# A change to a kernel

A Trainium2 kernel in Tile for eight cores. Each change is traced through the code before it is run; then its result is given, and at the end why.

## The inputs

From the reference program:

~~~python
kernel_name = 'mk_xattn_seq_d1_seqx_r4_e1c75d'
_drawn_inputs = setup_float32
def setup_float32(seed: int=0):
    np.random.seed(seed)
    _w = jnp.asarray
    def _rec_inputs():
        import jax
        import jax.numpy as jnp
        _rk = jax.random.key(0)
        x = -0.0002928 + 1 * jax.random.normal(jax.random.fold_in(_rk, 1), (128, 128, 256), jnp.float32)
        _lenS = 128 - jax.random.randint(jax.random.fold_in(_rk, 7), (128,), 0, max(1, 128 // 4) + 1, jnp.int32)
        _lenS2 = 128 - jax.random.randint(jax.random.fold_in(_rk, 8), (128,), 0, max(1, 128 // 4) + 1, jnp.int32)
        _ctx_1024P = jax.random.normal(jax.random.fold_in(_rk, 11), (128, 16, 256), jnp.float32)
        _ctx_1024c = jax.random.dirichlet(jax.random.fold_in(_rk, 511), 0.3 * jnp.ones((16,), jnp.float32), (128, 128))
        _ctx_1024t = jnp.einsum('bsk,bkd->bsd', _ctx_1024c, _ctx_1024P)
        _ctx_1024t = _ctx_1024t * jax.lax.rsqrt(jnp.mean(jnp.square(_ctx_1024t)) + 1e-12) * 0.953939
        ctx_1024 = -1.39393e-06 + 0.999914 * (_ctx_1024t + 0.3 * jax.random.normal(jax.random.fold_in(_rk, 611), (128, 128, 256), jnp.float32))
        return (x, ctx_1024)
    x, ctx_1024 = _rec_inputs()
    def _L0_xattn_setup():
        import jax, jax.numpy as jnp
        import numpy as np
        B, S, H, N_HEAD = (2, 512, 256, 16)
        NEG = float(-2 ** 32 + 1)
        EPS = 1e-08
        key = jax.random.key(0)
        ks = jax.random.split(key, 11)
        sc = 0.02
        return {'queries': jax.random.normal(ks[0], (B, S, H), dtype=jnp.float32), 'keys': jax.random.normal(ks[1], (B, S, H), dtype=jnp.float32), 'values': jax.random.normal(ks[2], (B, S, H), dtype=jnp.float32), 'Wq': jax.random.normal(ks[3], (H, H), dtype=jnp.float32) * sc, 'bq': jax.random.normal(ks[4], (H,), dtype=jnp.float32) * sc, 'Wk': jax.random.normal(ks[5], (H, H), dtype=jnp.float32) * sc, 'bk': jax.random.normal(ks[6], (H,), dtype=jnp.float32) * sc, 'Wv': jax.random.normal(ks[7], (H, H), dtype=jnp.float32) * sc, 'bv': jax.random.normal(ks[8], (H,), dtype=jnp.float32) * sc, 'Wo': jax.random.normal(ks[9], (H, H), dtype=jnp.float32) * sc, 'bo': jax.random.normal(ks[10], (H,), dtype=jnp.float32) * sc}
    _L0_xattn_all = _L0_xattn_setup()
    _L0_xattn_in = {k: v for k, v in _L0_xattn_all.items() if k in ('Wq', 'bq', 'Wk', 'bk', 'Wv', 'bv', 'Wo', 'bo')}
    del _L0_xattn_all
    return {'x': x, 'ctx_1024': ctx_1024, 'L0_xattn_Wq': _L0_xattn_in['Wq'], 'L0_xattn_bq': _L0_xattn_in['bq'], 'L0_xattn_Wk': _L0_xattn_in['Wk'], 'L0_xattn_bk': _L0_xattn_in['bk'], 'L0_xattn_Wv': _L0_xattn_in['Wv'], 'L0_xattn_bv': _L0_xattn_in['bv'], 'L0_xattn_Wo': _L0_xattn_in['Wo'], 'L0_xattn_bo': _L0_xattn_in['bo']}
def setup_float32(seed=0):
    import zlib
    import numpy as np
    out = dict(_drawn_inputs(seed))
    spreads = {}
    factors = {'ctx_1024': 3.093,
     'L0_xattn_Wq': 8.0,
     'L0_xattn_bq': 8.0,
     'L0_xattn_Wk': 8.0,
     'L0_xattn_bk': 49.5,
     'L0_xattn_Wv': 3.049,
     'L0_xattn_bv': 21.733,
     'L0_xattn_bo': 4.191}
    for name, (base, spread) in spreads.items():
        noise = np.random.default_rng([zlib.crc32(name.encode()), seed]).standard_normal(out[name].shape)
        drawn = base * np.exp(spread * noise) if base else spread * noise
        out[name] = jnp.asarray(drawn.astype(out[name].dtype))
    for name, factor in factors.items():
        out[name] = (out[name] * factor).astype(out[name].dtype)
    return out
def setup_inputs():
    return {k: jnp.asarray(v).astype(jnp.bfloat16) for k, v in setup_float32(0).items()}
~~~

## The kernel

This version passes the check below.

~~~python
import contextlib
from concourse import bass, mybir
from concourse.libnrt import (
    PhysicalAddress,
    get_dma_mask_from_physical,
    logical_to_physical_core_id,
)
from concourse.masks import make_identity
F32 = mybir.dt.float32
BF16 = mybir.dt.bfloat16
U32 = mybir.dt.uint32
ACT = mybir.ActivationFunctionType
ALU = mybir.AluOpType
NB = 16
NF = NB * 256 + 2
C0 = 72.0
NEG = -2.0 ** 32
RLO, RHI = 1e-35, 1e34
KS = 2.0 ** -103
PIECES = [(2 * i, 2 * i + 2) for i in range(7)] + [(14, 15), (15, 16)]
def input_shard_spec():
    return {}
def kernel(tc, ins, outs):
    nc = tc.nc
    x, ctx = ins["x"], ins["ctx_1024"]
    out = outs[0]
    with contextlib.ExitStack() as es, contextlib.ExitStack() as fast:
        cst = es.enter_context(tc.sbuf_pool(name="cst", bufs=1))
        big = es.enter_context(tc.sbuf_pool(name="big", bufs=1))
        wk = es.enter_context(tc.sbuf_pool(name="wk", bufs=2))
        wp = es.enter_context(tc.sbuf_pool(name="wp", bufs=8))
        pS = fast.enter_context(tc.psum_pool(name="pS", bufs=2))
        pR = fast.enter_context(tc.psum_pool(name="pR", bufs=2))
        pO = fast.enter_context(tc.psum_pool(name="pO", bufs=2))
        xs = big.tile([128, NB, 256], BF16, name="xs")
        cs = big.tile([128, NB, 256], BF16, name="cs")
        res = big.tile([128, NF], BF16, name="res")
        gat = big.tile([128, 7, NF], BF16, name="gat")
        nc.gpsimd.memset(gat[:, :, NB * 256:NF], 0.0)
        W = {n: cst.tile([128, 2, 256], BF16, name="w" + n) for n in ("Wk", "Wq", "Wv", "Wo")}
        def loadw(eng, n):
            eng.dma_start(out=W[n][:], in_=ins["L0_xattn_" + n].rearrange("(c p) f -> p c f", p=128))
        bcol = cst.tile([128, 3, 2], BF16, name="bcol")
        def loadb(eng, i, n):
            eng.dma_start(out=bcol[:, i, :], in_=ins["L0_xattn_" + n].rearrange("(c p) -> p c", p=128), allow_slow_non_contiguous=True)
        def loadx(rank, b0, b1):
            src = slice(rank * NB + b0, rank * NB + b1)
            nc.sync.dma_start(out=cs[:, b0:b1, :], in_=ctx[src].rearrange("b p f -> p b f"))
            nc.sync.dma_start(out=xs[:, b0:b1, :], in_=x[src].rearrange("b p f -> p b f"))
        bor = cst.tile([1, 257], BF16, name="bor")
        nc.vector.memset(bor[:, 256:257], 0.0)
        nbv = cst.tile([128, 256], BF16, name="nbv")
        for arm in tc.SwitchCoreId([mybir.EngineType.SP, mybir.EngineType.Activation], n=256):
            rank = arm.logical % 8
            loadw(nc.scalar, "Wk")
            loadx(rank, 0, 2)
            loadw(nc.scalar, "Wq")
            loadb(nc.sync, 1, "bk")
            loadb(nc.sync, 0, "bq")
            loadw(nc.scalar, "Wo")
            loadb(nc.scalar, 2, "bv")
            nc.scalar.dma_start(out=bor[:, 0:256], in_=ins["L0_xattn_bo"][None, :])
            loadx(rank, 2, 4)
            loadw(nc.sync, "Wv")
            nc.sync.dma_start(out=nbv[:], in_=ins["L0_xattn_bv"][None, :].broadcast_to([128, 256]))
            for b0 in (4, 8, 12):
                loadx(rank, b0, b0 + 4)
        wo = W["Wo"]
        mbias = cst.tile([128, 1], F32, name="mbias")
        nc.vector.memset(mbias[:], -C0)
        warm = cst.tile([128, 1], F32, name="warm")
        nc.scalar.activation(warm[:], mbias[:], ACT.Exp)
        zero = cst.tile([128, 512], BF16, name="zero")
        nc.vector.memset(zero[:].bitcast(U32), 0)
        ident = cst.tile([128, 128], BF16, name="ident")
        make_identity(nc, ident[:])
        par = cst.tile([128, 2], F32, name="par")
        hm = cst.tile([128, 8, 16], F32, name="hm")
        nc.gpsimd.memset(hm[:], 0.0)
        nc.gpsimd.affine_select(hm[:], hm[:], pattern=[[16, 8], [1, 16]], compare_op=ALU.not_equal, fill=1.0, base=0, channel_multiplier=-1)
        nc.vector.tensor_reduce(par[:], hm[:].rearrange("p (m s) i -> p s m i", s=2), axis=mybir.AxisListType.XY, op=ALU.add)
        Vx = []
        for i in range(3):
            v = cst.tile([128, 2, 16, 17], BF16, name=f"vx{i}")
            nc.gpsimd.memset(v[:, :, :, 16:17], 1.0)
            Vx.append(v)
        half = cst.tile([128, 4], F32, name="half")
        nc.gpsimd.memset(half[:], 0.5)
        one = cst.tile([128, 1], BF16, name="one")
        nc.gpsimd.memset(one[:], KS)
        fl = cst.tile([128, 4], F32, name="fl")
        bad = cst.tile([1, 1], mybir.dt.int32, name="bad")
        e1 = cst.tile([128, 1], BF16, name="e1")
        nc.gpsimd.memset(e1[:], 1.0)
        bqf = cst.tile([128, 2], F32, name="bqf")
        nbk = cst.tile([128, 2], BF16, name="nbk")
        Rall = cst.tile([128, 16, 17], F32, name="Rall")
        bY = cst.tile([128, 257], BF16, name="bY")
        e2 = cst.tile([128, 128], BF16, name="e2")
        nc.gpsimd.memset(bY[:], 0.0)
        nc.gpsimd.memset(e2[:], 0.0)
        nc.gpsimd.memset(e2[0:1], 1.0)
        nc.gpsimd.memset(e2[32:33], 1.0)
        bf = cst.tile([1, 257], F32, name="bf")
        bh = cst.tile([1, 257], F32, name="bh")
        def biasprep():
            pb = pR.tile([128, 512], F32, name="rot")
            for c in range(2):
                nc.tensor.matmul(pb[0:1, 0:256], lhsT=bcol[:, 2, c:c + 1], rhs=wo[:, c, :], start=c == 0, stop=c == 1)
            for c in range(2):
                nc.tensor.matmul(pb[0:1, 256:257], lhsT=bcol[:, 1, c:c + 1], rhs=one[:], start=c == 0, stop=c == 1)
            nc.vector.tensor_tensor(bf[:], pb[0:1, 0:257], bor[:], op=ALU.add)
            nc.vector.tensor_copy(bY[0:1, :], bf[:])
        def biaslow():
            nc.vector.tensor_tensor(bh[:], bf[:], bY[0:1, :], op=ALU.subtract)
            nc.vector.tensor_copy(bY[32:33, :], bh[:])
        T, KT, QT, Qz, P, S, ps, On, OT, po, rrs, mvs, sds, st6s = ({} for _ in range(14))
        def warm_pe(n):
            for i in range(n):
                w = pO.tile([128, 512], F32, name="po")
                nc.tensor.matmul(w[:, 0:256], lhsT=zero[:, 0:128], rhs=zero[:, 0:256], start=True, stop=True)
        def t_first(i, s):
            pt = pR.tile([128, 2, 2, 256], BF16, name="rot")
            for b in range(2):
                for c in range(2):
                    nc.tensor.transpose(pt[:, i, c, b * 128:(b + 1) * 128], s[:, b, c * 128:(c + 1) * 128], ident[:])
            nc.vector.tensor_copy(T[0][:, i].bitcast(U32), pt[:, i].bitcast(U32))
        def t_pe(p):
            ps["T", p] = pt = pR.tile([128, 2, 2, 256], BF16, name="rot")
            for i, s in enumerate((cs, xs)):
                for b in range(2):
                    for c in range(2):
                        nc.tensor.transpose(pt[:, i, c, b * 128:(b + 1) * 128], s[:, 2 * p + b, c * 128:(c + 1) * 128], ident[:])
        def t_copy(p):
            T[p] = t = wk.tile([128, 2, 2, 256], BF16, name="T", bufs=4)
            nc.vector.tensor_copy(t[:].bitcast(U32), ps.pop(("T", p))[:].bitcast(U32))
        def proj(p, i, w):
            ps[w, p] = a = pR.tile([128, 2, 256], F32, name="rot")
            for oc in range(2):
                oo = slice(oc * 128, (oc + 1) * 128)
                for ic in range(2):
                    nc.tensor.matmul(a[:, oc, :], lhsT=W[w][:, ic, oo], rhs=T[p][:, i, ic, :], start=ic == 0, stop=ic == 1)
        def k_pe(p):
            proj(p, 0, "Wk")
        def k_evac(p):
            a = ps.pop(("Wk", p))
            KT[p] = wk.tile([128, 2, 256], BF16, name="KT", bufs=4)
            nc.vector.tensor_tensor(KT[p][:], a[:], nbk[:].rearrange("p (c o) -> p c o", o=1).to_broadcast([128, 2, 256]), op=ALU.max)
        def q_pe(p):
            proj(p, 1, "Wq")
        def q_relu(p):
            a = ps.pop(("Wq", p))
            QT[p] = wk.tile([128, 2, 256], BF16, name="QT")
            for oc in range(2):
                nc.scalar.activation(QT[p][:, oc, :], a[:, oc, :], ACT.Relu, bias=bqf[:, oc:oc + 1])
        def q_z(p):
            Qz[p] = wk.tile([128, 2, 2, 256], BF16, name="Qz", bufs=4)
            for s in range(2):
                nc.vector.tensor_scalar(Qz[p][:, s], QT[p][:], par[:, s:s + 1], None, op0=ALU.mult)
        def v_pe(p):
            ps["Wv", p] = a = pR.tile([128, 2, 256], F32, name="rot")
            for b in range(2):
                tb = slice(b * 128, (b + 1) * 128)
                for ic in range(2):
                    nc.tensor.matmul(a[:, b, :], lhsT=T[p][:, 0, ic, tb], rhs=W["Wv"][:, ic, :], start=ic == 0, stop=ic == 1)
        def v_evac(p):
            a = ps.pop(("Wv", p))
            nb = nbv[:].rearrange("p (h d) -> p h d", d=16)[:, None, :, :].to_broadcast([128, 2, 16, 16])
            nc.vector.tensor_tensor(Vx[p % 3][:, :, :, 0:16], a[:].rearrange("p b (h d) -> p b h d", d=16), nb, op=ALU.max)
        def s_pe(e):
            B, hf = e // 2, e % 2
            p, tb = B // 2, slice((B % 2) * 128, (B % 2 + 1) * 128)
            S[e] = s_ = pS.tile([128, 2, 2, 2, 128], F32, name="st")
            for oc in range(2):
                for jj in range(2):
                    j = hf * 2 + jj
                    pr = slice(32 * j, 32 * j + 32)
                    nc.tensor.matmul(s_[:, jj, oc], lhsT=KT[p][pr, oc, tb], rhs=Qz[p][pr, :, oc, tb], start=True, stop=True)
        def exp(e):
            P[e] = p = wp.tile([128, 2, 2, 2, 128], BF16, name="P")
            nc.scalar.activation(p[:], S.pop(e)[:], ACT.Exp, bias=mbias[:], scale=0.25)
            pm = p[:].rearrange("p j o s q -> p (j o s) q")
            nc.gpsimd.affine_select(pm, pm, pattern=[[0, 8], [1, 128]], compare_op=ALU.is_ge, fill=0.0, base=0, channel_multiplier=-1)
        def pv_pe(B):
            p, b = B // 2, B % 2
            po[B] = o = pO.tile([128, 512], F32, name="po")
            nc.tensor.matmul(o[:, 272:273], lhsT=e2[:], rhs=bY[:, 256:257], start=True, stop=False)
            for c in range(2):
                nc.tensor.matmul(o[:, 272:273], lhsT=KT[p][:, c, b * 128:(b + 1) * 128], rhs=one[:], start=False, stop=c == 1)
            for hf in range(2):
                for oc in range(2):
                    for jj in range(2):
                        for s in range(2):
                            h = oc * 8 + (hf * 2 + jj) * 2 + s
                            nc.tensor.matmul(o[:, h:h + 257:16], lhsT=P[2 * B + hf][:, jj, oc, s, :], rhs=Vx[p % 3][:, b, h, :], start=True, stop=True)
        def o_recip(B):
            nc.vector.reciprocal(Rall[:, B], po[B][:, 256:273])
        def o_norm(B):
            On[B] = wk.tile([128, 16, 16], BF16, name="On")
            nc.vector.tensor_tensor(On[B][:], po[B][:, 0:256].rearrange("p (d h) -> p h d", h=16),
                                    Rall[:, B, 0:16].rearrange("p (h o) -> p h o", o=1).to_broadcast([128, 16, 16]), op=ALU.mult)
        def o_tr(B):
            pt = po[B][:, 288:416].bitcast(BF16).rearrange("p (c q) -> p c q", c=2)
            ob = On[B][:].rearrange("p h d -> p (h d)")
            for c in range(2):
                nc.tensor.transpose(pt[:, c, :], ob[:, c * 128:(c + 1) * 128], ident[:])
        def o_copy(B):
            OT[B] = wk.tile([128, 2, 128], BF16, name="OT")
            nc.scalar.copy(OT[B][:], po[B][:, 288:416].bitcast(BF16).rearrange("p (c q) -> p c q", c=2))
        def y_pe(B):
            nc.tensor.matmul(po[B][:, 0:256], lhsT=e2[:], rhs=bY[:, 0:256], start=True, stop=False)
            for c in range(2):
                nc.tensor.matmul(po[B][:, 0:256], lhsT=OT[B][:, c, :], rhs=wo[:, c, :], start=False, stop=c == 1)
        def resid(B):
            rrs[B] = wk.tile([128, 256], BF16, name="rr", bufs=6)
            nc.vector.scalar_tensor_tensor(rrs[B][:], po.pop(B)[:, 0:256], 0.0, xs[:, B, :], op0=ALU.max, op1=ALU.add)
        def stats(B):
            if B % 2 == 0:
                mvs[B // 2] = wk.tile([128, 2, 2], F32, name="mv", bufs=4)
            st6s[B] = wk.tile([128, 6], F32, name="st6")
            nc.vector.bn_stats(st6s[B][:], rrs[B][:])
        def aggr(B):
            nc.vector.bn_aggr(mvs[B // 2][:, B % 2, :], st6s[B][:])
        def pow_(p, b0=0, b1=2):
            if b0 == 0:
                sds[p] = wk.tile([128, 2], F32, name="sd")
            nc.gpsimd.tensor_tensor(sds[p][:, b0:b1], mvs[p][:, b0:b1, 1], half[:, b0:b1], op=ALU.pow)
        def sd_eps(p, b0=0, b1=2):
            sd = sds[p]
            nc.vector.tensor_scalar(sd[:, b0:b1], sd[:, b0:b1], (256.0 / 255.0) ** 0.5, 1e-8, op0=ALU.mult, op1=ALU.add)
        def sd_inv(p, b0=0, b1=2):
            nc.vector.reciprocal(sds[p][:, b0:b1], sds[p][:, b0:b1])
        def norm(p, b0=0, b1=2):
            for b in range(b0, b1):
                nc.vector.tensor_scalar(res[:, (2 * p + b) * 256:(2 * p + b + 1) * 256], rrs[2 * p + b][:], mvs[p][:, b, 0:1], sds[p][:, b:b + 1], op0=ALU.subtract, op1=ALU.mult)
        def piece(end):
            for pi, (b0, b1) in enumerate(PIECES):
                if b1 == end:
                    send(tc, cc, pi, b0, b1, gat, res, out)
        def do(f, i, n, *more):
            if 0 <= i < n:
                f(i, *more)
        ENG = mybir.EngineType
        with (tc.collective(replica_groups=[list(range(8))], shared_outs=[gat[:]], sems=len(PIECES)) as cc,
              tc.manual_schedule(engines={ENG.PE, ENG.Activation, ENG.DVE, ENG.Pool})):
            T[0] = wk.tile([128, 2, 2, 256], BF16, name="T", bufs=4)
            warm_pe(8)
            t_first(0, cs)
            warm_pe(2)
            t_first(1, xs)
            warm_pe(1)
            nc.vector.tensor_scalar(nbk[:], bcol[:, 1, :], -1.0, None, op0=ALU.mult)
            nc.vector.tensor_copy(bqf[:], bcol[:, 0, :])
            k_pe(0)
            q_pe(0)
            q_relu(0)
            k_evac(0)
            biasprep()
            warm_pe(4)
            q_z(0)
            biaslow()
            s_pe(0)
            s_pe(1)
            nc.vector.tensor_scalar(nbv[:], nbv[:], -1.0, None, op0=ALU.mult)
            exp(0)
            t_pe(1)
            t_copy(1)
            k_pe(1)
            k_evac(1)
            exp(1)
            s_pe(2)
            q_pe(1)
            exp(2)
            q_relu(1)
            v_pe(0)
            v_evac(0)
            s_pe(3)
            q_z(1)
            exp(3)
            t_pe(2)
            t_copy(2)
            s_pe(4)
            v_pe(1)
            v_evac(1)
            pv_pe(0)
            k_pe(2)
            k_evac(2)
            q_pe(2)
            last = 7
            for p in range(1, 8):
                e = 4 * p
                do(exp, e, 32)
                do(q_relu, p + 1, 8)
                do(s_pe, e + 1, 32)
                do(t_pe, p + 2, 8)
                do(sd_eps, p - 3, last)
                do(o_recip, 2 * p - 2, 16)
                do(sd_inv, p - 3, last)
                do(o_norm, 2 * p - 2, 16)
                do(stats, 2 * p - 4, 16)
                do(o_tr, 2 * p - 2, 16)
                do(norm, p - 3, last)
                do(aggr, 2 * p - 4, 16)
                do(y_pe, 2 * p - 3, 16)
                do(exp, e + 1, 32)
                do(o_copy, 2 * p - 2, 16)
                do(s_pe, e + 2, 32)
                do(t_copy, p + 2, 8)
                do(v_pe, p + 1, 8)
                do(pv_pe, 2 * p - 1, 16)
                do(q_z, p + 1, 8)
                do(resid, 2 * p - 3, 16)
                do(v_evac, p + 1, 8)
                if 0 <= p - 3 < last:
                    piece(2 * p - 4)
                do(exp, e + 2, 32)
                do(s_pe, e + 3, 32)
                do(k_pe, p + 2, 8)
                do(o_recip, 2 * p - 1, 16)
                do(stats, 2 * p - 3, 16)
                do(o_norm, 2 * p - 1, 16)
                do(aggr, 2 * p - 3, 16)
                do(y_pe, 2 * p - 2, 16)
                do(o_tr, 2 * p - 1, 16)
                if p < 7:
                    do(pow_, p - 2, last)
                do(exp, e + 3, 32)
                do(o_copy, 2 * p - 1, 16)
                do(s_pe, e + 4, 32)
                do(q_pe, p + 2, 8)
                if p == 7:
                    y_pe(13)
                    pow_(5)
                do(pv_pe, 2 * p, 16)
                do(k_evac, p + 2, 8)
                do(resid, 2 * p - 2, 16)
            resid(13)
            o_recip(14)
            sd_eps(5)
            o_norm(14)
            sd_inv(5)
            o_tr(14)
            o_copy(14)
            norm(5)
            piece(12)
            stats(12)
            stats(13)
            aggr(12)
            aggr(13)
            pow_(6)
            pv_pe(15)
            y_pe(14)
            resid(14)
            o_recip(15)
            sd_eps(6)
            o_norm(15)
            sd_inv(6)
            o_tr(15)
            o_copy(15)
            norm(6)
            piece(14)
            stats(14)
            aggr(14)
            pow_(7, 0, 1)
            nc.vector.tensor_reduce(fl[:, 0:1], Rall[:], axis=mybir.AxisListType.XY, op=ALU.min)
            y_pe(15)
            resid(15)
            sd_eps(7, 0, 1)
            stats(15)
            sd_inv(7, 0, 1)
            aggr(15)
            pow_(7, 1, 2)
            norm(7, 0, 1)
            piece(15)
            nc.vector.tensor_reduce(fl[:, 1:2], Rall[:], axis=mybir.AxisListType.XY, op=ALU.max)
            sd_eps(7, 1, 2)
            sd_inv(7, 1, 2)
            nc.vector.tensor_scalar(fl[:, 0:1], fl[:, 0:1], RLO, None, op0=ALU.is_ge)
            norm(7, 1, 2)
            nc.vector.scalar_tensor_tensor(fl[:, 2:3], fl[:, 1:2], RHI, fl[:, 0:1], op0=ALU.is_le, op1=ALU.mult)
            nc.vector.tensor_scalar(res[:, NB * 256:NF], fl[:, 2:3].to_broadcast([128, 2]), -1.0, 1.0, op0=ALU.mult, op1=ALU.add)
            piece(16)
            pf = pR.tile([128, 2, 256], F32, name="rot")
            nc.tensor.matmul(pf[0:1, 0, 0:1], lhsT=e1[:], rhs=res[:, NB * 256:NB * 256 + 1], start=True, stop=True)
            nc.tensor.matmul(pf[0:1, 0, 1:8], lhsT=e1[:], rhs=gat[:, :, NB * 256], start=True, stop=True)
            nc.vector.tensor_reduce(fl[0:1, 3:4], pf[0:1, 0, 0:8], axis=mybir.AxisListType.X, op=ALU.add)
            nc.vector.tensor_copy(bad[:], fl[0:1, 3:4])
        fast.close()
        with tc.If(nc.values_load(bad[:], min_val=0, max_val=1024) != 0):
            exact(tc, ins, out, W, ident, hm, bcol, nbv, bor)
def send(tc, cc, pi, b0, b1, gat, res, out):
    nc = tc.nc
    total = 3 * 16 + 4 * 8
    ov = out.rearrange("(r b) p f -> r p b f", b=NB)
    sl = slice(b0 * 256, NF if b1 == NB else b1 * 256)
    for arm in tc.SwitchCoreId([mybir.EngineType.Pool, mybir.EngineType.SP], n=256):
        rank = arm.logical % 8
        if rank == 0:
            nc.sync.dma_start(out=ov[0][:, b0:b1, :], in_=res[:, b0 * 256:b1 * 256].rearrange("p (b f) -> p b f", f=256))
            if pi == 0:
                cc.wait_entry_barrier(synchronizes=[gat[:, :, sl]])
            cc.wait_inc(cc.sems[pi], total, acquire=[gat[:, :, sl]])
            for b in range(b0, b1):
                nc.sync.dma_start(out=ov[1:8, :, b, :].rearrange("r p f -> p r f"), in_=gat[:, :, b * 256:b * 256 + 256])
        else:
            node = arm.node_id_4
            dst = logical_to_physical_core_id(arm.logical - rank, node & 1, trn_type="TRN2")
            src = int(arm) % 128
            pa = PhysicalAddress.from_phys(dst)
            cc.remote_dma(gat[:, rank - 1, sl], res[:, sl], remote_sem=cc.sems[pi],
                          pid=pa.pnc, routing_id=pa.rid, dma_engine_mask=get_dma_mask_from_physical(src, dst))
def exact(tc, ins, out, W, ident, hm, bcol, nbv, bor):
    nc = tc.nc
    with (tc.sbuf_pool(name="fs", bufs=1) as fs, tc.psum_pool(name="fp", bufs=1) as fp):
        def sb(shape, dt, name):
            return fs.tile(shape, dt, name="f_" + name)
        def psum(shape, dt, name):
            return fp.tile(shape, dt, name="f_" + name)
        h8 = sb([128, 8], F32, "h8")
        nc.vector.tensor_reduce(h8[:], hm[:], axis=mybir.AxisListType.X, op=ALU.add)
        bf = sb([128, 2, 2], F32, "bf")
        nc.vector.tensor_copy(bf[:], bcol[:, 0:2, :])
        one = sb([128, 128], BF16, "one")
        nc.vector.memset(one[:], 1.0)
        half = sb([128, 1], F32, "half")
        nc.vector.memset(half[:], 0.5)
        with tc.For_i(0, 128, 1) as i:
            cx = sb([128, 2, 256], BF16, "cx")
            nc.sync.dma_start(out=cx[:, 0, :], in_=ins["ctx_1024"][bass.ds(i, 1)].rearrange("b p f -> p (b f)"))
            nc.sync.dma_start(out=cx[:, 1, :], in_=ins["x"][bass.ds(i, 1)].rearrange("b p f -> p (b f)"))
            pt = psum([128, 2, 2, 128], BF16, "pt")
            for a in range(2):
                for c in range(2):
                    nc.tensor.transpose(pt[:, a, c, :], cx[:, a, c * 128:(c + 1) * 128], ident[:])
            T = sb([128, 2, 2, 128], BF16, "T")
            nc.vector.tensor_copy(T[:], pt[:])
            KQ = sb([128, 2, 2, 128], BF16, "KQ")
            pq = psum([128, 2, 2, 128], F32, "pq")
            for a, w in enumerate(("Wk", "Wq")):
                for oc in range(2):
                    for ic in range(2):
                        nc.tensor.matmul(pq[:, a, oc, :], lhsT=W[w][:, ic, oc * 128:(oc + 1) * 128], rhs=T[:, a, ic, :], start=ic == 0, stop=ic == 1)
            for a in range(2):
                for oc in range(2):
                    nc.vector.tensor_scalar(KQ[:, a, oc, :], pq[:, a, oc, :], bf[:, 1 - a, oc:oc + 1], 0.0, op0=ALU.add, op1=ALU.max)
            pv = psum([128, 256], F32, "pv")
            for ic in range(2):
                nc.tensor.matmul(pv[:], lhsT=T[:, 0, ic, :], rhs=W["Wv"][:, ic, :], start=ic == 0, stop=ic == 1)
            vf = sb([128, 256], F32, "vf")
            V = sb([128, 256], BF16, "V")
            nc.vector.tensor_tensor(vf[:], pv[:], nbv[:], op=ALU.subtract)
            nc.vector.tensor_scalar(V[:], vf[:], 0.0, None, op0=ALU.max)
            pk = psum([128, 128], F32, "pk")
            for c in range(2):
                nc.tensor.matmul(pk[:], lhsT=one[:], rhs=KQ[:, 0, c, :], start=c == 0, stop=c == 1)
            keep = sb([128, 128], F32, "keep")
            drop = sb([128, 128], F32, "drop")
            nc.vector.tensor_scalar(keep[:], pk[:], 0.0, None, op0=ALU.not_equal)
            nc.vector.tensor_scalar(drop[:], keep[:], -1.0, -NEG, op0=ALU.add, op1=ALU.mult)
            On = sb([128, 256], BF16, "On")
            for h in range(16):
                oc, m = h // 8, h % 8
                Qm = sb([128, 128], BF16, "Qm")
                nc.vector.tensor_scalar(Qm[:], KQ[:, 1, oc, :], h8[:, m:m + 1], None, op0=ALU.mult)
                psc = psum([128, 128], F32, "psc")
                nc.tensor.matmul(psc[:], lhsT=Qm[:], rhs=KQ[:, 0, oc, :], start=True, stop=True)
                t = sb([128, 128], F32, "t")
                nc.vector.scalar_tensor_tensor(t[:], psc[:], 0.25, keep[:], op0=ALU.mult, op1=ALU.mult)
                nc.vector.tensor_tensor(t[:], t[:], drop[:], op=ALU.add)
                nc.gpsimd.affine_select(t[:], t[:], pattern=[[-1, 128]], compare_op=ALU.is_ge, fill=NEG, base=0, channel_multiplier=1)
                mx = sb([128, 2], F32, "mx")
                nc.vector.tensor_reduce(mx[:, 0:1], t[:], axis=mybir.AxisListType.X, op=ALU.max)
                nc.vector.tensor_scalar(t[:], t[:], mx[:, 0:1], None, op0=ALU.subtract)
                p = sb([128, 128], BF16, "p")
                nc.scalar.activation(p[:], t[:], ACT.Exp)
                ppt = psum([128, 128], BF16, "ppt")
                nc.tensor.transpose(ppt[:], p[:], ident[:])
                pT = sb([128, 128], BF16, "pT")
                nc.vector.tensor_copy(pT[:], ppt[:])
                nc.vector.tensor_reduce(mx[:, 0:1], p[:], axis=mybir.AxisListType.X, op=ALU.add)
                nc.vector.reciprocal(mx[:, 1:2], mx[:, 0:1])
                po = psum([128, 16], F32, "po")
                nc.tensor.matmul(po[:], lhsT=pT[:], rhs=V[:, h * 16:h * 16 + 16], start=True, stop=True)
                nc.vector.tensor_scalar(On[:, h * 16:h * 16 + 16], po[:], mx[:, 1:2], None, op0=ALU.mult)
            pot = psum([128, 2, 128], BF16, "pt")
            for c in range(2):
                nc.tensor.transpose(pot[:, c, :], On[:, c * 128:(c + 1) * 128], ident[:])
            OT = sb([128, 2, 128], BF16, "OT")
            nc.vector.tensor_copy(OT[:], pot[:])
            py = psum([128, 256], F32, "pv")
            nc.tensor.matmul(py[:], lhsT=one[0:1, :], rhs=bor[:, 0:256], start=True, stop=False)
            for c in range(2):
                nc.tensor.matmul(py[:], lhsT=OT[:, c, :], rhs=W["Wo"][:, c, :], start=False, stop=c == 1)
            rr = sb([128, 256], F32, "rr")
            nc.vector.scalar_tensor_tensor(rr[:], py[:], 0.0, cx[:, 1, :], op0=ALU.max, op1=ALU.add)
            st6 = sb([128, 6], F32, "st6")
            mv = sb([128, 2], F32, "mv")
            nc.vector.bn_stats(st6[:], rr[:])
            nc.vector.bn_aggr(mv[:], st6[:])
            sd = sb([128, 1], F32, "sd")
            nc.gpsimd.tensor_tensor(sd[:], mv[:, 1:2], half[:], op=ALU.pow)
            nc.vector.tensor_scalar(sd[:], sd[:], (256.0 / 255.0) ** 0.5, 1e-8, op0=ALU.mult, op1=ALU.add)
            nc.vector.reciprocal(sd[:], sd[:])
            y = sb([128, 256], BF16, "y")
            nc.vector.tensor_scalar(y[:], rr[:], mv[:, 0:1], sd[:], op0=ALU.subtract, op1=ALU.mult)
            nc.sync.dma_start(out=out[bass.ds(i, 1)].rearrange("b p f -> p (b f)"), in_=y[:])
~~~

## The check

Each version is built for the chip and then run in the instruction-level simulator with its race detector on. The run must end, and the outputs must be finite and agree with the reference within bounds. A version can fail by a data race, a semaphore race, a deadlock, NaN or inf, wrong values, a read of memory that it has not written, or a refusal by the build. The simulator fills memory that was never written with NaN and refuses most reads of bytes that still belong to an earlier tile. Tile gives a tile its slot at its first write; tiles of one tag take their slots in the order in which the code first writes them, while other ready work may be reordered; a deadlock over slots is found when the kernel is built. The race detector takes semaphore waits and drains, with what follows from them, as order. Queue order serves between TensorE's matmuls and transposes, except in the row-tile case below; on another engine it does not order a compute instruction's write after an earlier compute instruction's read, whatever the distance. It also counts as data races, when nothing orders them, two engines on one PSUM bank and 32-partition quadrant, reads included; two matmuls from different row tiles of one tiling mode into one bank and quadrant; and two Pool instructions in which different Q7 cores both read or both write the same 16 partitions, the cores being counted from each operand's start partition. A wait on an engine's compute instruction covers its earlier compute instructions. Most reads of SBUF or PSUM bytes last written under another tensor's name are refused, padding included.

## Change 1, to the kernel above

~~~diff
--- before.py
+++ after.py
@@ -13,7 +13,7 @@
 ALU = mybir.AluOpType
 NB = 16
 NF = NB * 256 + 2
-C0 = 72.0
+C0 = 76.0
 NEG = -2.0 ** 32
 RLO, RHI = 1e-35, 1e34
 KS = 2.0 ** -103
@@ -47,8 +47,7 @@
             src = slice(rank * NB + b0, rank * NB + b1)
             nc.sync.dma_start(out=cs[:, b0:b1, :], in_=ctx[src].rearrange("b p f -> p b f"))
             nc.sync.dma_start(out=xs[:, b0:b1, :], in_=x[src].rearrange("b p f -> p b f"))
-        bor = cst.tile([1, 257], BF16, name="bor")
-        nc.vector.memset(bor[:, 256:257], 0.0)
+        bor = cst.tile([1, 256], BF16, name="bor")
         nbv = cst.tile([128, 256], BF16, name="nbv")
         for arm in tc.SwitchCoreId([mybir.EngineType.SP, mybir.EngineType.Activation], n=256):
             rank = arm.logical % 8
@@ -59,7 +58,7 @@
             loadb(nc.sync, 0, "bq")
             loadw(nc.scalar, "Wo")
             loadb(nc.scalar, 2, "bv")
-            nc.scalar.dma_start(out=bor[:, 0:256], in_=ins["L0_xattn_bo"][None, :])
+            nc.scalar.dma_start(out=bor[:], in_=ins["L0_xattn_bo"][None, :])
             loadx(rank, 2, 4)
             loadw(nc.sync, "Wv")
             nc.sync.dma_start(out=nbv[:], in_=ins["L0_xattn_bv"][None, :].broadcast_to([128, 256]))
@@ -93,23 +92,21 @@
         e1 = cst.tile([128, 1], BF16, name="e1")
         nc.gpsimd.memset(e1[:], 1.0)
         bqf = cst.tile([128, 2], F32, name="bqf")
-        nbk = cst.tile([128, 2], BF16, name="nbk")
+        bkf = cst.tile([128, 2], F32, name="bkf")
         Rall = cst.tile([128, 16, 17], F32, name="Rall")
-        bY = cst.tile([128, 257], BF16, name="bY")
+        bY = cst.tile([128, 256], BF16, name="bY")
         e2 = cst.tile([128, 128], BF16, name="e2")
         nc.gpsimd.memset(bY[:], 0.0)
         nc.gpsimd.memset(e2[:], 0.0)
         nc.gpsimd.memset(e2[0:1], 1.0)
         nc.gpsimd.memset(e2[32:33], 1.0)
-        bf = cst.tile([1, 257], F32, name="bf")
-        bh = cst.tile([1, 257], F32, name="bh")
+        bf = cst.tile([1, 256], F32, name="bf")
+        bh = cst.tile([1, 256], F32, name="bh")
         def biasprep():
             pb = pR.tile([128, 512], F32, name="rot")
             for c in range(2):
                 nc.tensor.matmul(pb[0:1, 0:256], lhsT=bcol[:, 2, c:c + 1], rhs=wo[:, c, :], start=c == 0, stop=c == 1)
-            for c in range(2):
-                nc.tensor.matmul(pb[0:1, 256:257], lhsT=bcol[:, 1, c:c + 1], rhs=one[:], start=c == 0, stop=c == 1)
-            nc.vector.tensor_tensor(bf[:], pb[0:1, 0:257], bor[:], op=ALU.add)
+            nc.vector.tensor_tensor(bf[:], pb[0:1, 0:256], bor[:], op=ALU.add)
             nc.vector.tensor_copy(bY[0:1, :], bf[:])
         def biaslow():
             nc.vector.tensor_tensor(bh[:], bf[:], bY[0:1, :], op=ALU.subtract)
@@ -134,29 +131,25 @@
         def t_copy(p):
             T[p] = t = wk.tile([128, 2, 2, 256], BF16, name="T", bufs=4)
             nc.vector.tensor_copy(t[:].bitcast(U32), ps.pop(("T", p))[:].bitcast(U32))
-        def proj(p, i, w):
-            ps[w, p] = a = pR.tile([128, 2, 256], F32, name="rot")
-            for oc in range(2):
-                oo = slice(oc * 128, (oc + 1) * 128)
+        def qk_pe(p, oc):
+            ps["QK", p, oc] = a = pR.tile([128, 2, 256], F32, name="rot")
+            oo = slice(oc * 128, (oc + 1) * 128)
+            for i, w in enumerate(("Wk", "Wq")):
                 for ic in range(2):
-                    nc.tensor.matmul(a[:, oc, :], lhsT=W[w][:, ic, oo], rhs=T[p][:, i, ic, :], start=ic == 0, stop=ic == 1)
-        def k_pe(p):
-            proj(p, 0, "Wk")
-        def k_evac(p):
-            a = ps.pop(("Wk", p))
-            KT[p] = wk.tile([128, 2, 256], BF16, name="KT", bufs=4)
-            nc.vector.tensor_tensor(KT[p][:], a[:], nbk[:].rearrange("p (c o) -> p c o", o=1).to_broadcast([128, 2, 256]), op=ALU.max)
-        def q_pe(p):
-            proj(p, 1, "Wq")
-        def q_relu(p):
-            a = ps.pop(("Wq", p))
-            QT[p] = wk.tile([128, 2, 256], BF16, name="QT")
-            for oc in range(2):
-                nc.scalar.activation(QT[p][:, oc, :], a[:, oc, :], ACT.Relu, bias=bqf[:, oc:oc + 1])
-        def q_z(p):
-            Qz[p] = wk.tile([128, 2, 2, 256], BF16, name="Qz", bufs=4)
+                    nc.tensor.matmul(a[:, i, :], lhsT=W[w][:, ic, oo], rhs=T[p][:, i, ic, :], start=ic == 0, stop=ic == 1)
+        def k_evac(p, oc):
+            if oc == 0:
+                KT[p] = wk.tile([128, 2, 256], BF16, name="KT", bufs=4)
+            nc.vector.tensor_scalar(KT[p][:, oc, :], ps["QK", p, oc][:, 0, :], bkf[:, oc:oc + 1], 0.0, op0=ALU.add, op1=ALU.max)
+        def q_relu(p, oc):
+            if oc == 0:
+                QT[p] = wk.tile([128, 2, 256], BF16, name="QT")
+            nc.scalar.activation(QT[p][:, oc, :], ps["QK", p, oc][:, 1, :], ACT.Relu, bias=bqf[:, oc:oc + 1])
+        def q_z(p, oc):
+            if oc == 0:
+                Qz[p] = wk.tile([128, 2, 2, 256], BF16, name="Qz", bufs=4)
             for s in range(2):
-                nc.vector.tensor_scalar(Qz[p][:, s], QT[p][:], par[:, s:s + 1], None, op0=ALU.mult)
+                nc.vector.tensor_scalar(Qz[p][:, s, oc, :], QT[p][:, oc, :], par[:, s:s + 1], None, op0=ALU.mult)
         def v_pe(p):
             ps["Wv", p] = a = pR.tile([128, 2, 256], F32, name="rot")
             for b in range(2):
@@ -184,9 +177,8 @@
         def pv_pe(B):
             p, b = B // 2, B % 2
             po[B] = o = pO.tile([128, 512], F32, name="po")
-            nc.tensor.matmul(o[:, 272:273], lhsT=e2[:], rhs=bY[:, 256:257], start=True, stop=False)
-            for c in range(2):
-                nc.tensor.matmul(o[:, 272:273], lhsT=KT[p][:, c, b * 128:(b + 1) * 128], rhs=one[:], start=False, stop=c == 1)
+            for c in range(2):
+                nc.tensor.matmul(o[:, 272:273], lhsT=KT[p][:, c, b * 128:(b + 1) * 128], rhs=one[:], start=c == 0, stop=c == 1)
             for hf in range(2):
                 for oc in range(2):
                     for jj in range(2):
@@ -204,11 +196,14 @@
             ob = On[B][:].rearrange("p h d -> p (h d)")
             for c in range(2):
                 nc.tensor.transpose(pt[:, c, :], ob[:, c * 128:(c + 1) * 128], ident[:])
+        def o_copy_dve(B):
+            OT[B] = wk.tile([128, 2, 128], BF16, name="OT")
+            nc.vector.tensor_copy(OT[B][:].bitcast(U32).rearrange("p c q -> p (c q)"), po[B][:, 288:416].bitcast(U32))
         def o_copy(B):
             OT[B] = wk.tile([128, 2, 128], BF16, name="OT")
             nc.scalar.copy(OT[B][:], po[B][:, 288:416].bitcast(BF16).rearrange("p (c q) -> p c q", c=2))
         def y_pe(B):
-            nc.tensor.matmul(po[B][:, 0:256], lhsT=e2[:], rhs=bY[:, 0:256], start=True, stop=False)
+            nc.tensor.matmul(po[B][:, 0:256], lhsT=e2[:], rhs=bY[:], start=True, stop=False)
             for c in range(2):
                 nc.tensor.matmul(po[B][:, 0:256], lhsT=OT[B][:, c, :], rhs=wo[:, c, :], start=False, stop=c == 1)
         def resid(B):
@@ -243,142 +238,133 @@
         ENG = mybir.EngineType
         with (tc.collective(replica_groups=[list(range(8))], shared_outs=[gat[:]], sems=len(PIECES)) as cc,
               tc.manual_schedule(engines={ENG.PE, ENG.Activation, ENG.DVE, ENG.Pool})):
+            last = 7
             T[0] = wk.tile([128, 2, 2, 256], BF16, name="T", bufs=4)
             warm_pe(8)
             t_first(0, cs)
             warm_pe(2)
             t_first(1, xs)
             warm_pe(1)
-            nc.vector.tensor_scalar(nbk[:], bcol[:, 1, :], -1.0, None, op0=ALU.mult)
+            nc.vector.tensor_copy(bkf[:], bcol[:, 1, :])
             nc.vector.tensor_copy(bqf[:], bcol[:, 0, :])
-            k_pe(0)
-            q_pe(0)
-            q_relu(0)
-            k_evac(0)
+            for oc in range(2):
+                qk_pe(0, oc)
+                q_relu(0, oc)
+                k_evac(0, oc)
+                q_z(0, oc)
             biasprep()
-            warm_pe(4)
-            q_z(0)
+            t_pe(1)
+            s_pe(0)
+            exp(0)
+            s_pe(1)
+            t_copy(1)
             biaslow()
-            s_pe(0)
-            s_pe(1)
             nc.vector.tensor_scalar(nbv[:], nbv[:], -1.0, None, op0=ALU.mult)
-            exp(0)
-            t_pe(1)
-            t_copy(1)
-            k_pe(1)
-            k_evac(1)
+            qk_pe(1, 0)
+            k_evac(1, 0)
+            q_relu(1, 0)
             exp(1)
-            s_pe(2)
-            q_pe(1)
-            exp(2)
-            q_relu(1)
-            v_pe(0)
-            v_evac(0)
-            s_pe(3)
-            q_z(1)
-            exp(3)
-            t_pe(2)
-            t_copy(2)
-            s_pe(4)
-            v_pe(1)
-            v_evac(1)
-            pv_pe(0)
-            k_pe(2)
-            k_evac(2)
-            q_pe(2)
-            last = 7
-            for p in range(1, 8):
-                e = 4 * p
-                do(exp, e, 32)
-                do(q_relu, p + 1, 8)
-                do(s_pe, e + 1, 32)
-                do(t_pe, p + 2, 8)
-                do(sd_eps, p - 3, last)
-                do(o_recip, 2 * p - 2, 16)
-                do(sd_inv, p - 3, last)
-                do(o_norm, 2 * p - 2, 16)
-                do(stats, 2 * p - 4, 16)
-                do(o_tr, 2 * p - 2, 16)
-                do(norm, p - 3, last)
-                do(aggr, 2 * p - 4, 16)
-                do(y_pe, 2 * p - 3, 16)
-                do(exp, e + 1, 32)
-                do(o_copy, 2 * p - 2, 16)
-                do(s_pe, e + 2, 32)
-                do(t_copy, p + 2, 8)
-                do(v_pe, p + 1, 8)
-                do(pv_pe, 2 * p - 1, 16)
-                do(q_z, p + 1, 8)
-                do(resid, 2 * p - 3, 16)
-                do(v_evac, p + 1, 8)
-                if 0 <= p - 3 < last:
-                    piece(2 * p - 4)
-                do(exp, e + 2, 32)
-                do(s_pe, e + 3, 32)
-                do(k_pe, p + 2, 8)
-                do(o_recip, 2 * p - 1, 16)
-                do(stats, 2 * p - 3, 16)
-                do(o_norm, 2 * p - 1, 16)
-                do(aggr, 2 * p - 3, 16)
-                do(y_pe, 2 * p - 2, 16)
-                do(o_tr, 2 * p - 1, 16)
-                if p < 7:
-                    do(pow_, p - 2, last)
-                do(exp, e + 3, 32)
-                do(o_copy, 2 * p - 1, 16)
-                do(s_pe, e + 4, 32)
-                do(q_pe, p + 2, 8)
-                if p == 7:
-                    y_pe(13)
-                    pow_(5)
-                do(pv_pe, 2 * p, 16)
-                do(k_evac, p + 2, 8)
-                do(resid, 2 * p - 2, 16)
+            qk_pe(1, 1)
+            q_z(1, 0)
+            k_evac(1, 1)
+            for B in range(15):
+                m = B // 2
+                e = 2 * B + 2
+                do(o_copy, B - 2, 13)
+                if B == 0:
+                    q_relu(1, 1)
+                if 2 <= B - 1:
+                    do(q_relu, (B - 1) // 2 + 2, 8, (B - 1) % 2)
+                if B == 1:
+                    q_relu(2, 0)
+                s_pe(e)
+                exp(e)
+                s_pe(e + 1)
+                exp(e + 1)
+                do(o_recip, B - 1, 16)
+                do(o_norm, B - 1, 16)
+                if B == 0:
+                    q_z(1, 1)
+                if 2 <= B - 1:
+                    do(q_z, (B - 1) // 2 + 2, 8, (B - 1) % 2)
+                if B == 1:
+                    q_z(2, 0)
+                if B == 0:
+                    t_pe(2)
+                    t_copy(2)
+                    v_pe(0)
+                    v_evac(0)
+                    pv_pe(0)
+                    qk_pe(2, 0)
+                    k_evac(2, 0)
+                    continue
+                do(qk_pe, m + 2, 8, B % 2)
+                do(o_tr, B - 1, 16)
+                do(k_evac, m + 2, 8, B % 2)
+                do(y_pe, B - 2, 16)
+                if B % 2 == 0:
+                    do(sd_eps, m - 2, last)
+                    do(sd_inv, m - 2, last)
+                    do(norm, m - 2, last)
+                    do(t_pe, m + 3, 8)
+                else:
+                    if B == 1:
+                        t_pe(3)
+                        t_copy(3)
+                    do(v_pe, m + 1, 8)
+                do(resid, B - 2, 16)
+                pv_pe(B)
+                if B % 2 == 0:
+                    if 0 <= m - 2:
+                        piece(2 * m - 2)
+                    do(t_copy, m + 3, 8)
+                else:
+                    do(v_evac, m + 1, 8)
+                do(stats, B - 2, 16)
+                do(aggr, B - 2, 16)
+                if B % 2 == 1:
+                    do(pow_, m - 1, last)
+            o_copy_dve(13)
+            y_pe(13)
+            o_recip(14)
+            o_norm(14)
             resid(13)
-            o_recip(14)
-            sd_eps(5)
-            o_norm(14)
-            sd_inv(5)
             o_tr(14)
-            o_copy(14)
-            norm(5)
-            piece(12)
-            stats(12)
+            o_copy_dve(14)
             stats(13)
-            aggr(12)
             aggr(13)
             pow_(6)
-            pv_pe(15)
             y_pe(14)
             resid(14)
-            o_recip(15)
+            stats(14)
+            aggr(14)
             sd_eps(6)
-            o_norm(15)
             sd_inv(6)
-            o_tr(15)
-            o_copy(15)
             norm(6)
             piece(14)
-            stats(14)
-            aggr(14)
+            pv_pe(15)
+            o_recip(15)
+            o_norm(15)
+            o_tr(15)
+            o_copy_dve(15)
             pow_(7, 0, 1)
             nc.vector.tensor_reduce(fl[:, 0:1], Rall[:], axis=mybir.AxisListType.XY, op=ALU.min)
+            sd_eps(7, 0, 1)
+            sd_inv(7, 0, 1)
+            norm(7, 0, 1)
+            piece(15)
             y_pe(15)
+            nc.vector.tensor_reduce(fl[:, 1:2], Rall[:], axis=mybir.AxisListType.XY, op=ALU.max)
+            nc.vector.tensor_scalar(fl[:, 0:1], fl[:, 0:1], RLO, None, op0=ALU.is_ge)
+            nc.vector.scalar_tensor_tensor(fl[:, 2:3], fl[:, 1:2], RHI, fl[:, 0:1], op0=ALU.is_le, op1=ALU.mult)
+            nc.vector.tensor_scalar(res[:, NB * 256:NF], fl[:, 2:3].to_broadcast([128, 2]), -1.0, 1.0, op0=ALU.mult, op1=ALU.add)
             resid(15)
-            sd_eps(7, 0, 1)
             stats(15)
-            sd_inv(7, 0, 1)
             aggr(15)
             pow_(7, 1, 2)
-            norm(7, 0, 1)
-            piece(15)
-            nc.vector.tensor_reduce(fl[:, 1:2], Rall[:], axis=mybir.AxisListType.XY, op=ALU.max)
             sd_eps(7, 1, 2)
             sd_inv(7, 1, 2)
-            nc.vector.tensor_scalar(fl[:, 0:1], fl[:, 0:1], RLO, None, op0=ALU.is_ge)
             norm(7, 1, 2)
-            nc.vector.scalar_tensor_tensor(fl[:, 2:3], fl[:, 1:2], RHI, fl[:, 0:1], op0=ALU.is_le, op1=ALU.mult)
-            nc.vector.tensor_scalar(res[:, NB * 256:NF], fl[:, 2:3].to_broadcast([128, 2]), -1.0, 1.0, op0=ALU.mult, op1=ALU.add)
             piece(16)
             pf = pR.tile([128, 2, 256], F32, name="rot")
             nc.tensor.matmul(pf[0:1, 0, 0:1], lhsT=e1[:], rhs=res[:, NB * 256:NB * 256 + 1], start=True, stop=True)
~~~

### Trace

1. The hunks, in order.
 - `C0` goes from 72 to 76. It is the exp bias through `mbias`.
 - `bor`, `bY`, `bf`, `bh` shrink from 257 to 256 columns. The `bor` memset and the bk-sum matmuls of `biasprep` go.
 - `nbk` (BF16, negated) becomes `bkf` (F32).
 - `proj`, `k_pe`, `q_pe` become `qk_pe(p, oc)`: one "rot" tile per oc, K at index 0 and Q at index 1. `k_evac`, `q_relu`, `q_z` work per oc on KT, QT, Qz.
 - `pv_pe` drops the bias matmul into column 272, and `y_pe` uses the whole of `bY`.
 - `o_copy_dve` is new, on OT.
 - The schedule is rewritten as a loop over `B` in 0..14 with a new tail.

2. Does the new K path keep the meaning? Formerly K was max(a, -bk) with corrections added elsewhere. Now `tensor_scalar(... bkf[:, oc:oc+1], 0.0, op0=ALU.add, op1=ALU.max)` gives relu(a + bk) directly. The key sum in column 272 therefore needs no bk term, and `start=c == 0` opens its group. VectorE reads one PSUM tensor and one SBUF pointer scalar, which is legal. `bkf` is written by the `tensor_copy` before `k_evac(0, 0)`. The values agree.

3. Are the narrowed bias tiles covered? `bor[:]` is loaded whole by the DMA. `bf` takes `pb[0:1, 0:256]`, written by two matmuls. `bY` is memset, then rows 0 and 32 are filled. In the loop, `y_pe(0)` first comes at B=2, after `biaslow`. Closed.

4. C0 = 76 multiplies every exp by the same e^-4, in numerator and denominator alike. The reciprocal range grows by a factor of 55, and values outside RLO..RHI still raise the flag that leads to `exact`. Nothing here settles a failure.

5. Can the two "rot" slots lock the in-order engines? Prologue order on PE: t_first, t_first, qk(0,0), qk(0,1), biasprep, t_pe(1), qk(1,0), qk(1,1). biasprep takes the slot of qk(0,0), whose readers `q_relu(0,0)` and `k_evac(0,0)` are first in the queues of ScalarE and VectorE. t_pe(1) needs qk(0,1) read, which follows. qk(1,0) needs the bf add, which stands before `t_copy(1)`. qk(1,1) needs `t_copy(1)`. No cycle.

6. At B=0 the slots go t_pe(2), v_pe(0), qk(2,0). t_pe(2) needs `q_relu(1,0)`, issued before exp(1); v_pe(0) needs `q_relu(1,1)`, which heads B=0 on ScalarE; qk(2,0) needs `t_copy(2)`. At B=1 the slots go qk(2,1) after v_evac(0), t_pe(3) after `q_relu(2,0)` and `k_evac(2,0)`, and v_pe(1) after the readers of qk(2,1). At B=2: qk(3,0) after `t_copy(3)`, t_pe(4) after v_evac(1). At B=3: qk(3,1) after `q_relu(3,0)`. The build finds no slot cycle in these trips.

7. The pO slots: pv_pe(2) at B=2 takes the slot of po[0], whose last reader `resid(0)` precedes it. In the tail pv_pe(15) follows `resid(13)`. For pS, `s_pe(e)` takes the slot of `e-2`, whose exp was issued earlier. Neither queue turns back on itself.

8. Does every (p, oc) get its three evacuations? The `qk_pe` calls are (0,0), (0,1), (1,0), (1,1), (2,0) at B=0, (2,1) at B=1 (m=0, B%2=1), (3,0) at B=2, (3,1) at B=3, and so on to (7,1) at B=11. `k_evac` follows each at the same trip, so KT is complete.

9. `q_relu` by hand: (0,0), (0,1), (1,0) in the prologue and (1,1) at B=0. At B=1 the line `if B == 1: q_relu(2, 0)` applies. At B=2 the guard `if 2 <= B - 1` tests 2 <= 1, which is false, and neither special case matches. At B=3 the formula gives (3-1)//2+2 = 3 and oc = 0, so (3,0). At B=4 it gives (3,1). At B=12 it gives (7,1).
 The pair (2,1) is in no call. The formula at B=2 would have produced it, but the guard skips B=2.

10. Is (2,1) covered for `q_z`? Its calls carry the same guard: (1,1) at B=0, (2,0) at B=1, nothing at B=2, (3,0) at B=3. `Qz[2]` is allocated by the oc=0 call, and only `Qz[p][:, s, oc, :]` with oc=0 is written. Its oc=1 half, 2 × 256 elements per partition, is never written.

11. Who reads it? At B=3, e = 8. `s_pe(8)` has B=4, p=2, and for oc=1 issues `rhs=Qz[p][pr, :, oc, tb]`, that is `Qz[2][0:32, :, 1, 0:128]`. `Qz` has bufs=4, and tiles 0, 1, 2 take their slots in that order, so `Qz[2]` is the first user of its slot. No earlier tile's values stand there: the bytes were never written, and the simulator holds NaN in them. Had the read gone through, scores for heads 8 to 15 in batches 4 and 5 would be NaN.

12. The remaining places, briefly. `o_copy_dve` reads PSUM as U32 and writes SBUF as U32, 128 words on each side. `norm(5)` is in the loop at B=14 after `pow_(5)` at B=13. Pieces 2 to 12 come from the even trips and 14, 15, 16 from the tail. `resid(11)` at B=13 reuses the slot of rr[5], whose norm ran at B=8. No earlier failure shows.

13. Weighing: the missing evacuation is certain on every schedule and on every core. No build-time slot cycle or race was found ahead of it. The forecast is a read of never-written bytes in `Qz[2]`, oc=1, at `s_pe(8)`; NaN in the scores would be the consequence of the same read.

Verdict before the run: it reads memory that it has not written, or goes out of bounds (chance of passing: 3 in 100).

### Result

The version read memory that it had not written, or went out of bounds.

~~~text
concourse.bass_interp.WorkerFailure: Worker process crashed during simulation: 1 (exit code 1), 2 (exit code 1), 3 (exit code 1), 4 (exit code 1), 5 (exit code 1), 6 (exit code 1), 7 (exit code 1), 8 (exit code 1)
Worker 1 raised RuntimeError: Attempt to read data for sbuf tensor Qz_5234 (id: 56) accessed memory that's uninitialized
(The other workers' errors are in this exception's `raised`, and on stderr.)
~~~

## Trying a fix

Steps 9 to 11 found this fault: `Qz_5234` (id 56) on worker 1 is likely `Qz[2]`, read at oc=1 by `s_pe(8)`. A repair must supply `q_relu(2, 1)` and `q_z(2, 1)`; admitting B=2 in both guards does so through the existing formula.

~~~diff
--- before.py
+++ after.py
@@ -274,5 +274,5 @@
                 if B == 0:
                     q_relu(1, 1)
-                if 2 <= B - 1:
+                if 1 <= B - 1:
                     do(q_relu, (B - 1) // 2 + 2, 8, (B - 1) % 2)
                 if B == 1:
@@ -286,5 +286,5 @@
                 if B == 0:
                     q_z(1, 1)
-                if 2 <= B - 1:
+                if 1 <= B - 1:
                     do(q_z, (B - 1) // 2 + 2, 8, (B - 1) % 2)
                 if B == 1:
~~~

B=2 now yields (2, 1) for both calls, before `s_pe(8)` at B=3; B=1 stays with the special case. The new risk is a slot cycle: `v_pe(1)` may wait for `q_relu(2, 1)`, which stands behind `o_copy(0)`. That copy needs only `o_tr(0)`, earlier on TensorE, so the wait ends. The tile counts stay. A fault hidden in later trips, or the range under `C0 = 76.0`, remains possible but looks unlikely. Chance of passing: 85 in 100.

The patched version passed the check.

The patched version passed in the simulator and was not run on a chip. The run confirms that the half named by steps 9 to 11 was what was missing, and that the added `q_relu(2, 1)` brings no slot cycle. Both guards changed together, so neither hunk is proven alone. The patch cures the fault, adds only the missing work, and gives up no part of the change.

## Why change 1 failed

The rule that decides the case is that a matmul's read of bytes never written is refused; it comes from the stated check and the message. With `bufs=4` the third Qz tile need not reuse an earlier tile's slot. Before the change `q_z` wrote both halves in one call.

A chip's result could come out wrong too (not run): the code would multiply keys by whatever bytes lay there, for heads 8 to 15 of each core's batches 4 and 5.

The trace in hindsight. The forecast was right. Step 9 decided it by running the guard at B = 2, and steps 10 and 11 carried the gap to the first reader.

Step 5 has a slip: `q_relu(0,0)` and `k_evac(0,0)` are not "first in the queues of ScalarE and VectorE". The `warm` activation precedes the one; the `t_first`, `bkf` and `bqf` copies, among others, precede the other. None of these waits on biasprep, so its finding of no cycle stands.

The result confirms a Qz read. The patched version settles for the check the doubts over `C0`, the narrowed bias tiles and the slot orders of steps 5 to 7, since it keeps those lines and changes only the two guards.

To carry over. When a per-tile step is split into halves and spread over loop trips by a formula plus special cases, list every (tile, half) pair with the trip that writes it, especially at the seam between special cases and formula, and compare with the first reader.
